# A change to a kernel

A Trainium2 kernel in raw Bass. Each change is traced through the code before it is run; then its result is given, and at the end why.

## The inputs

The reference program's inputs, by name, type and shape:

~~~text
L0_attn_x: float32 [4, 1024, 512]
L0_attn_Wq: float32 [512, 512]
L0_attn_Wk: float32 [512, 512]
L0_attn_Wv: float32 [512, 512]
L0_attn_Wo: float32 [512, 512]
L0_attn_rms_w: float32 [512]
L0_ffn_W_syn: float32 [2048, 512]
L0_ffn_b_syn: float32 [2048]
L0_ffn_W_out: float32 [512, 2048]
L0_ffn_b_out: float32 [512]
L0_ffn_gamma: float32 [512]
L0_ffn_beta: float32 [512]
~~~

## The kernel

This version passes the check below. Parts that the changes do not touch are left out, as marked.

~~~python
from contextlib import ExitStack
import concourse.bass as bass
from concourse import mybir
F32 = mybir.dt.float32
F16 = mybir.dt.float16
BF16 = mybir.dt.bfloat16
I32 = mybir.dt.int32
ALU = mybir.AluOpType
ACT = mybir.ActivationFunctionType
AX = mybir.AxisListType
P = 128
E = 512
H, DH = 16, 32
# ... lines 14 to 16 left out
NB = N // P
# ... lines 18 to 34 left out
def build(nc, x, Wq, Wk, Wv, Wo, rms_w, W_syn, b_syn, W_out, b_out, gamma, beta,
          t_rot, t_dmask, t_qdec, t_kdec, t_rc, t_keep, t_ident, t_iota, out):
    ctx = ExitStack()
    with ctx:
# ... lines 39 to 77 left out
        Pr = sb("Pr", [P, 2, 4, P], F32)
        unused = Pr.rearrange("p r j c -> p (r j c)").bitcast(F16)
        pair_c = sb("pair_c", [P, 2 * E], F32)
        rt = pair_c[:, 0:E]
        vd = pair_c[:, E:2 * E]
        hl = sb("hl", [P, 2, N], F16)
        xrn = sb("xrn", [P, RING, 2, E], F32)
        xr, xn = xrn[:, :, 0, :], xrn[:, :, 1, :]
        xhl = sb("xhl", [P, 2, E], F16)
        xT = sb("xT", [P, 2, 2 * KB, P], F16)
        pair_a = sb("pair_a", [P, 2 * E], F32)
        aT = pair_a[:, 0:E].rearrange("p (g c) -> p g c", g=HG)
        sq = pair_a[:, E:2 * E].rearrange("p (g c) -> p g c", g=HG)
        weighed = [Pr[:, 0], Pr[:, 1], aT, sq]
        state = sb("state", [P, P], F32)
        kvs = sb("kvs", [P, P], F32)
        pair_b = sb("pair_b", [P, 2 * E], F32)
        y, o = pair_b[:, 0:E], pair_b[:, E:2 * E]
        cand = sb("cand", [P, 2, SEGS * 8], F32)
        top = sb("top", [P, RANKS], F32)
        sel = sb("sel", [P, RANKS], F32)
        st6 = sb("st6", [P, 2, 6], F32)
        seed6 = sb("seed6", [P, 4, 6], F32)
        c = sb("c", [P, 64], F32)
        names = {}
        def col(name, n=1):
            k = names.setdefault(name, sum(m for m in widths.values()))
            widths.setdefault(name, n)
            return c[:, k:k + n]
        widths = {}
        mv, ve, r256, nm = col("mv", 2), col("ve"), col("r256"), col("nm")
        mvD, veD, rD = col("mvD", 2), col("veD"), col("rD")
        mrD = col("mrD")
        veR, rstdR = col("veR"), col("rstdR")
        evenR, backR, unitsR = (col(k) for k in ("evenR", "backR", "unitsR"))
        mhalf, half = col("mhalf"), col("half")
        xsum, xmean, xvar, eps_x = (col(k) for k in ("xsum", "xmean", "xvar", "eps_x"))
        ysum, ymean, yvar, eps_y = (col(k) for k in ("ysum", "ymean", "yvar", "eps_y"))
        none_left, crowded = col("none_left"), col("crowded")
        nt0, nt1, pre, nt2, t2 = (col(k) for k in ("nt0", "nt1", "pre", "nt2", "t2"))
        s1, s2, s3, rank, val, m8, fail, thr = (col(k) for k in ("s1", "s2", "s3", "rank", "val", "m8", "fail", "thr"))
        ndh, noff, vq = col("ndh"), col("noff"), col("vq")
        gs, so, ppp = col("gs"), col("so"), col("ppp")
        scale_syn, scale_out = col("scale_syn"), col("scale_out")
        fb8 = col("fb8", 8)
        tops = col("tops", 5)
        wo_back, wo_units, out_units = col("wo_back"), col("wo_units"), col("out_units")
        failed = fail.bitcast(BF16)[:, 0:1]
        failint = sb("failint", [P, 1], I32)
        pc = sb("pc", [P, 64], F32)
        rmsw = sb("rmsw", [P, KB], F32)
        syn_thr, out_thr = (pc[:, 21:22], pc[:, 22:23]), (pc[:, 46:47], pc[:, 47:48])
        bs16 = cand[:, 1, 0:N // P]
        halfrows = [m.bitcast(F16) for m in (pair_a, pair_b, pair_c)]
        signs_a, signs_b, _ = halfrows
        woutT32 = woutT.rearrange("p b n -> p (b n)").bitcast(F32)
        syn_in = [woutT32[:, 0:N], woutT32[:, N:2 * N], area1[:, 0:N], area1[:, N:2 * N]]
        out_in = [hl.rearrange("p a n -> p (a n)").bitcast(F32), area1[:, 3 * N:4 * N], syn_in[0], syn_in[1]]
        qkv_in = area2.rearrange("p (m b d) -> p m b d", m=3, b=KB)
        slot3, slot4 = (xrn[:, n].rearrange("p a n -> p (a n)").bitcast(F16) for n in (3, 4))
        syn_t = [hl[:, 0, :], hl[:, 1, :], slot3, unused]
        syn_other = [signs_a, signs_b, signs_a, slot4]
        out_t = [slot4, slot4, slot4, slot3]
        halves_3 = [ahl.rearrange("p a g c -> p (a g c)"), xhl.rearrange("p a n -> p (a n)")]
        proj = [pb("proj0"), pb("proj1")]
        rows4 = ctx.enter_context(nc.psum_tensor("rows4", [P, HG * 512], F32))[:]
        sbank = [rows4[:, i * 512:(i + 1) * 512] for i in range(HG)]
        p_av = sbank[3]
        p_ffn, p_wo = pb("p_ffn"), pb("p_wo")
        heads_out = rows4.rearrange("p (i n) -> p i n", i=HG)[:, :, 0:P]
        dmask4 = dmask.rearrange("p (b i) c -> p i b c", i=HG)
        flips = {1: [sbank[1], sbank[2], p_av, p_ffn], 3: [sbank[1], sbank[2], p_av, p_ffn]}
        x_flips = [[sbank[1], sbank[2]], [p_av, sbank[0]]]
        half_ffn = [p_ffn[:, 0:E // 2], p_av[:, 0:E // 2]]
        h_flips = [proj[0], proj[1], sbank[1], sbank[2]]
        rowsums = {"syn": p_wo[:, 8:12], "out": p_wo[:, 16:20]}
        S = {k: sem(k) for k in (
            *(f"{w}_loaded{q}" for w in ("syn", "out") for q in range(4)), *(f"qkv_loaded{m}" for m in range(3)),
            "synT0", "synT2", "syn_flip", "syn_flat1", "syn_flat3", "x_flip", *(f"outT{q}" for q in range(4)),
            "ident_loaded", "ident16_ready", "rot_loaded", "b_loaded", "bb_loaded", "rows_loaded", "tables_loaded", "dmask_loaded", "wo_loaded", "constants",
            "qkv_abs", "row_ready", "row_top", "row_all", "qkv_scale", "qkv_whi0", "qkv_whi1", "qkv_whi2", "qkv_wlo",
            "bsyn_max", "bout_ready", "syn_abs", "syn_absv", "syn_sum", "syn_thr", "syn_sign", "syn_tern",
            "out_abs", "out_sum", "out_mean", "out_thr", "out_sign", *(f"out_tern{q}" for q in range(4)), "gb_scale", "gb_ready", "wo_scaled", "wo_abs", "wo_factor", "wo_high", "wo_low", "spread", "spread_root",
            "x_loaded0", "x_loaded1", "ln_stat", "r256_ready", "nm_ready", "xn_ready", "xh_ready", "xl_ready", "xT_ready",
            "qkv_done", "z_done", "qkv_out", "z_out", "rot_step", "vd_ready", "beta_added", "xnb_ready",
            "qT_joined", "qTd_ready", "qk_hi", "qk_lo", "qST", "kST", "scores_done", "P_ready", "inter_done", "av_done",
            "aT_ready", "units_ready", "wo_seeded", "ffn_seeded", "diag_ready", "factors_spread", "an_ready", "ah_ready", "al_ready", "sq_ready", "kv_done", "ss_done", "veR_ready", "rstdR_ready", "even_ready", "rest_step", "row_units", "wo_done", "att_added",
            "sq_sum", "kvs_ready", "state_ready",
            "guess_step", "guess_ready", "sum1", "sum2", "sum3", "nt_step", "w_out", "seg_done", "top_step",
            "hq_ready", "hq_flip", "hq_high", "hq_low", "half_stat", "t_ready", "fail_ready", "fail_all", "fail_count", "general", "thr_ready", "h_ready", "hi_ready", "lo_ready", "hiT", "loT",
            "ffn_done", "y_ready", "yst", "rD_ready", "yn_ready", "yg_ready", "out_ready", "out_stored", "seed", "passed")}
        block = ctx.enter_context(nc.Block())
        class Tile:
            def __init__(self, i, k):
                self.n = i * 2 + k
                self.par = k % 2
                self.half = i + k // 2
        def wait(eng, name, tile, per, n):
            value = tile.n * per + n
            if value <= 0:
                return
            eng.wait_ge(S[name], value)
        def carried(n):
            return n - (n + CHUNKS - 1) // CHUNKS
        def kept(n):
            return n - n // CHUNKS
        def scaled(n):
            return carried(n) - n // CHUNKS
        def wait_for(eng, name, value):
            if value > 0:
                eng.wait_ge(S[name], value)
        def has_state(t):
            return t.n % CHUNKS > 0
        def leaves_state(t):
            return t.n % CHUNKS < CHUNKS - 1
        def apart(eng):
            eng.sem_inc(S["passed"], 1)
        def slot(ring, t):
            return ring[:, t.n % RING, :]
        def run_steps(eng, step):
            for s in range(NT - 1):
                step(eng, s // 2, s % 2)
        def net(d):
            return slot(xn, d) if d.n >= NT - 3 else y
        def final(d):
            return slot(xn, d) if d.n >= NT - 3 else o
        def turn(b, n):
            return (0, 1, 3, 2)[n] if b.n == 0 else n
        T28, T29, T30, T31 = Tile(NT // 2 - 2, 0), Tile(NT // 2 - 2, 1), Tile(NT // 2 - 1, 0), Tile(NT // 2 - 1, 1)
        def stage(i, p, k):
            t = Tile(i, p + k)
            return t if 0 <= t.n < NT else None
        @block.sync
        def _(sp):
            def rows(vector, n):
                return vector.rearrange("(a n) -> a n", a=1).broadcast_to([P, n])
            def load(dst, src, name):
# ... lines 215 to 223 left out
            def load_wo():
                for k in range(4):
                    for chunks, first in ((slice(k, 4), 32 * k), (slice(0, k), P * (4 - k))):
                        n = chunks.stop - chunks.start
                        if n:
                            rows32 = slice(32 * k, 32 * k + 32)
                            load(wo_in[rows32, chunks, :], bass.AP(Wo.tensor, first * E, [[E, 32], [160 * E, n], [1, E]]), "wo_loaded")
                            weights = bass.AP(rms_w.tensor, first % P * KB + first // P, [[KB, 32], [32 * KB + 1, n]])
                            sp.dma_start(rmsw[rows32, chunks], weights,
# ... lines 233 to 329 left out
        def _(act):
# ... lines 331 to 409 left out
            def state_scaled(t):
                wait_for(act, "state_ready", kept(t.n))
# ... lines 412 to 414 left out
                for g in range(HG):
                    head = slice(g * DH, (g + 1) * DH)
                    nc.scalar.activation(kvs[:, head], state[:, head], ACT.Copy,
                                         scale=rc[:, t.n % CHUNKS, g:g + 1]).then_inc(S["kvs_ready"], 1)
            def search_begun(t):
                wait(act, "guess_ready", t, 1, 1)
                nc.scalar.activation(pre, nt0, ACT.Identity, bias=noff).then_inc(S["nt_step"], 1)
# ... lines 422 to 503 left out
            def first_count(t):
                wait(act, "guess_ready", t, 1, 1)
                wait(act, "z_out", t, 4, 4)
                wait(act, "av_done", t, 1, 0)
                nc.scalar.activation(unused, z[:, t.par, :], ACT.Sign, bias=nt0, accum_out=s1).then_inc(S["sum1"], 1)
# ... lines 509 to 528 left out
            def attention_out(t):
# ... lines 530 to 533 left out
                nc.scalar.activation(sq, heads_out, ACT.Square).then_inc(S["sq_ready"], 1)
# ... lines 535 to 650 left out
        def _(pool):
# ... lines 652 to 655 left out
            nc.gpsimd.memset(state, 0.0).then_inc(S["constants"], 1)
# ... lines 657 to 665 left out
            def biases(a):
                wait(pool, "xl_ready", a, 1, 1)
                nc.gpsimd.tensor_tensor(slot(xn, a), slot(xn, a), boutx, ALU.add).then_inc(S["xnb_ready"], 1)
                if a.n == 0:
                    nc.gpsimd.tensor_tensor(slot(xr, a), slot(xr, a), bet, ALU.add).then_inc(S["beta_added"], 1)
# ... lines 671 to 682 left out
            def rotary_added(b):
# ... lines 684 to 686 left out
                nc.gpsimd.tensor_tensor(q4[:, :, :, 0:8], q4[:, :, :, 0:8], r4, ALU.add).then_inc(S["rot_step"], 1)
# ... lines 688 to 694 left out
            def q_joined(t):
                wait(pool, "qST", t, 16, 16)
                wait_for(pool, "inter_done", carried(t.n))
                nc.gpsimd.tensor_tensor(qTd, qkT[:, 0, 0], qkT[:, 0, 1], ALU.add).then_inc(S["qT_joined"], 1)
            def v_decayed(t):
# ... lines 700 to 703 left out
                nc.gpsimd.tensor_tensor(vd.rearrange("p (h e) -> p h e", h=H),
                                        v[:, t.par, :].rearrange("p (h e) -> p h e", h=H),
                                        kdec.unsqueeze(2).to_broadcast([P, H, DH]), ALU.mult).then_inc(S["vd_ready"], 1)
# ... lines 707 to 727 left out
            def root_of_squares(u):
                wait(pool, "veR_ready", u, 1, 1)
                nc.gpsimd.tensor_tensor(rstdR, veR, mhalf, ALU.pow).then_inc(S["rstdR_ready"], 1)
# ... lines 731 to 744 left out
            def squares_added(t):
                wait(pool, "sq_ready", t, 1, 1)
                nc.gpsimd.tensor_tensor(sq[:, 0:2, :], sq[:, 0:2, :], sq[:, 2:4, :], ALU.add).then_inc(S["sq_sum"], 1)
                wait(pool, "sq_sum", t, 2, 1)
                nc.gpsimd.tensor_tensor(sq[:, 0, :], sq[:, 0, :], sq[:, 1, :], ALU.add).then_inc(S["sq_sum"], 1)
# ... lines 750 to 752 left out
            def out_added(d):
# ... lines 754 to 757 left out
                nc.gpsimd.tensor_tensor(final(d), net(d), slot(xr, d), ALU.add).then_inc(S["out_ready"], 1)
            def out_threshold():
                pool.wait_ge(S["out_mean"], 1)
                nc.gpsimd.tensor_scalar(out_thr[0], scale_out, 1e-8, 0.5, ALU.add, ALU.mult).then_inc(S["out_thr"], 1)
# ... lines 762 to 834 left out
        def _(pe):
# ... lines 836 to 858 left out
            def syn_flipped(q):
                for g in range(4):
                    if q == 3:
                        pe.wait_ge(S["syn_flat1"], g + 1)
                    for k in range(KB):
                        at = slice(g * E + k * P, g * E + (k + 1) * P)
                        for n, signs in enumerate((syn_other[q], syn_t[q])):
                            pe.wait_ge(S["syn_sign"], q - 1 + n + 1)
                            last = nc.tensor.matmul(flips[q][g][:, k * P:(k + 1) * P], signs[:, at], ident16,
                                                    start=n == 0, stop=n == 1)
                    last.then_inc(S["syn_flip"], 1)
            def x_flipped(a):
                for l, name in enumerate(("xh_ready", "xl_ready")):
                    wait(pe, name, a, 1, 1)
                    for k in range(KB):
                        last = nc.tensor.matmul(x_flips[a.n][l][:, k * P:(k + 1) * P], xhl[:, l, k * P:(k + 1) * P],
                                                ident16, start=True, stop=True)
                    last.then_inc(S["x_flip"], 1)
            def projection(b, n, between=None):
                if n == 0:
                    wait(pe, "xT_ready", b, 16, 16)
                if b.n < 2 and (b.n, n) in after:
                    pe.wait_ge(S[after[b.n, n][0]], after[b.n, n][1])
                elif n < 2:
                    wait(pe, "z_out", b, 4, n - 1)
                elif n < 5:
                    wait(pe, "qkv_out", b, 3, n - 1)
                else:
                    wait(pe, "z_out", b, 4, turn(b, n - 3) - 1)
                if n < 3:
                    halves = ((0, 0), (1, 0), (0, 1)) if b.n == 0 else ((0, 0), (0, 1), (1, 0))
                    terms = [(k, l, w) for l, w in halves for k in range(KB)] if b.n == 0 else [
                        (k, l, w) for k in range(KB) for l, w in halves]
                    pairs = [(k + KB * l, wqkv[:, w, k, n * E:(n + 1) * E]) for k, l, w in terms]
                else:
                    pairs = [(k, wsynT[:, 4 * (n - 3):4 * (n - 2), k % KB, :]) for k in range(2 * KB)]
                if b.n == 0 and n < 3:
                    pe.wait_ge(S[f"qkv_whi{n}"], 1)
                elif b.n == 0:
                    if n in (3, 5):
                        pe.wait_ge(S[f"synT{n - 3}"], 16)
                    else:
                        pe.wait_ge(S["syn_flat1" if n == 4 else "syn_flat3"], 4)
                bank = proj[(b.par + (n if n < 3 else 3 + turn(b, n - 3))) % 2]
                for m, (k, w) in enumerate(pairs):
                    if b.n == 0 and n < 3 and m == 2 * KB:
                        if between:
                            between()
                        pe.wait_ge(S["qkv_wlo"], n + 1)
                    last = nc.tensor.matmul(bank, xT[:, b.par, k, :], w, start=m == 0, stop=m == len(pairs) - 1)
                last.then_inc(S["qkv_done" if n < 3 else "z_done"], 1)
            def prologue():
                first, second = Tile(0, 0), Tile(0, 1)
                pe.wait_ge(S["ident_loaded"], 16)
                pe.wait_ge(S["constants"], 7)
                pe.wait_ge(S["ident16_ready"], 1)
                x_flipped(first)
                row_flipped(0)
                row_spread(0)
                row_flipped(1)
                row_spread(1)
                def third_row():
                    row_flipped(2)
                    row_spread(2)
                projection(first, 0, third_row)
                x_flipped(second)
                projection(first, 1)
                row_flipped(3)
                projection(first, 2)
                projection(second, 0)
                sums_spread("syn")
                projection(second, 1)
                pe.wait_ge(S["syn_thr"], 1)
                row_spread(3)
                syn_flipped(1)
                projection(second, 2)
                projection(first, 3)
                syn_flipped(3)
                projection(first, 4)
                projection(first, 6)
                row_flipped(4)
                projection(first, 5)
                row_spread(4)
            def rows32(n):
                return slice(32 * n, 32 * n + 32)
            def head_out(b, i):
                return sbank[i][rows32((i - b) % 4), 0:P]
            def scores(t):
                wait(pe, "qST", t, 16, 16)
                wait(pe, "kST", t, 16, 16)
                wait(pe, "sq_ready", t, 1, 0)
                wait_for(pe, "state_ready", kept(t.n))
                wait(pe, "veR_ready", t, 1, 0)
                wait(pe, "fail_count", t, 1, 0)
                wait(pe, "an_ready", t, 1, 0)
                for b in range(HG):
                    for l, m in ((0, 0), (0, 1), (1, 0)):
                        for i in range(HG):
                            last = nc.tensor.matmul(sbank[i][:, b * P:(b + 1) * P], qkT[rows32(i), 1, l, b, :],
                                                    qkT[rows32(i), 0, m, b, :], start=l + m == 0, stop=l == 1)
                last.then_inc(S["scores_done"], 1)
            def values(t):
                wait(pe, "P_ready", t, 4, 4)
                for b in range(HG):
                    for i in range(HG):
                        h = 4 * b + i
                        last = nc.tensor.matmul(head_out(b, i), v[:, t.par, h * DH:(h + 1) * DH], weighed[i][:, b, :],
                                                start=not has_state(t), stop=True, skip_group_check=True)
                last.then_inc(S["av_done"], 1)
            def earlier_values(t):
                wait_for(pe, "qTd_ready", carried(t.n + 1))
                wait_for(pe, "state_ready", kept(t.n))
                wait(pe, "P_ready", t, 4, 4)
                for b in range(HG):
                    for i in range(HG):
                        last = nc.tensor.matmul(head_out(b, i), state[rows32(i), b * DH:(b + 1) * DH], qTd[rows32(i), b, :],
                                                start=True, stop=False, skip_group_check=True)
                last.then_inc(S["inter_done"], 1)
            def state_added(t):
                wait_for(pe, "vd_ready", kept(t.n + 1))
                wait(pe, "sq_ready", t, 1, 1)
                for h in range(H):
                    b, i = h // 4, h % 4
                    last = nc.tensor.matmul(sbank[2][rows32(i), b * DH:(b + 1) * DH],
                                            qk[:, t.par, E + h * DH:E + (h + 1) * DH],
                                            vd[:, h * DH:(h + 1) * DH], start=True, stop=True)
                last.then_inc(S["kv_done"], 1)
            def failures(u):
                wait(pe, "fail_ready", u, 1, 1)
                wait(pe, "sq_ready", u, 1, 1)
                nc.tensor.matmul(sbank[1][:, 0:1], ones16, failed, start=True, stop=True).then_inc(S["fail_all"], 1)
            def factors_spread(u):
                wait(pe, "diag_ready", u, 1, 1)
                nc.tensor.matmul(sbank[2][:, P:2 * P], ones16, diag, start=True, stop=True).then_inc(S["factors_spread"], 1)
            def network_high(d, between=None, at=10):
                wait(pe, "hiT", d, 16, 16)
                wait(pe, "ffn_seeded", d, 1, 0)
                for k in range(NB):
                    if k == at and between:
                        between()
                    nc.tensor.matmul(p_ffn, hT[:, k, :], woutT[:, k, :], start=False, stop=False, skip_group_check=True)
            def first_network(u):
                d = Tile(0, 0)
                wait(pe, "hiT", d, 16, 16)
                for q in (0, 2, 3):
                    pe.wait_ge(S[f"outT{q}"], 16)
                for k in range(2 * NB):
                    if k == 6:
                        squares_summed(u)
                    if k == 7:
                        failures(u)
                    if k == NB:
                        wait(pe, "loT", d, 16, 16)
                    for cols in (slice(0, P), slice(2 * P, E)):
                        nc.tensor.matmul(p_ffn[:, cols], hT[:, k, :], woutT[:, k % NB, cols],
                                         start=k == 0 and cols.start == 0, stop=False, skip_group_check=True)
                pe.wait_ge(S["outT1"], 16)
                for k in range(2 * NB):
                    last = nc.tensor.matmul(p_ffn[:, P:2 * P], hT[:, k, :], woutT[:, k % NB, P:2 * P],
                                            start=False, stop=k == 2 * NB - 1, skip_group_check=True)
                last.then_inc(S["ffn_done"], 1)
            def network_low(d, between=None):
                wait(pe, "loT", d, 16, 16)
                for k in range(NB):
                    if k == 4 and between:
                        between()
                    last = nc.tensor.matmul(p_ffn, hT[:, NB + k, :], woutT[:, k, :], start=False, stop=k == NB - 1,
                                            skip_group_check=True)
                last.then_inc(S["ffn_done"], 1)
            def attention_projected(u, between=None):
                wait(pe, "ah_ready", u, 1, 1)
                if u.n == 0:
                    pe.wait_ge(S["wo_low"], 1)
                    pe.wait_ge(S["out_mean"], 1)
                wait(pe, "wo_seeded", u, 1, 0)
                terms = [(l, w, g) for l, w in ((0, 0), (0, 1), (1, 0)) for g in range(HG)]
                for m, (l, w, g) in enumerate(terms):
                    if l and g == 0 and between:
                        between()
                    if l and g == 0:
                        wait(pe, "al_ready", u, 1, 1)
                    last = nc.tensor.matmul(p_wo, ahl[:, l, g, :], wo[:, w, g, :], start=m == 0 and u.n == 0,
                                            stop=m == len(terms) - 1, skip_group_check=True)
                last.then_inc(S["wo_done"], 1)
            def squares_summed(t):
                wait(pe, "sq_sum", t, 2, 2)
                nc.tensor.matmul(sbank[0][:, 0:1], sq[:, 0, :], ones[:, 0:1], start=True, stop=True).then_inc(S["ss_done"], 1)
            def step(pe, i, p):
                b, t, u, d = (stage(i, p, k) for k in (1, 0, -1, -2))
                if u and u.n == 0:
                    failures(u)
                if d and d.n == 0:
                    first_network(u)
                elif d:
                    network_high(d, lambda: failures(u))
                    network_low(d)
                if b.n > 1:
                    if t.n > 2:
                        factors_spread(u)
                    for n in range(3):
                        projection(b, n)
                        if n == 0 and t.n <= 2:
                            factors_spread(u)
                scores(t)
                projection(b, 3)
                if t.n == 0:
                    sums_spread("out")
                if u:
                    attention_projected(u)
                projection(b, 4)
                if has_state(t):
                    earlier_values(t)
                values(t)
                projection(b, 5)
                if leaves_state(t):
                    state_added(t)
                projection(b, 6)
                if t.n != 1:
                    squares_summed(t)
            def last_failures():
                wait(pe, "fail_ready", T31, 1, 1)
                wait(pe, "veR_ready", T31, 1, 1)
                nc.tensor.matmul(sbank[0][:, 1:2], ones16, failed, start=True, stop=True).then_inc(S["fail_all"], 1)
            def last_sums():
                wait(pe, "sq_ready", T31, 1, 1)
                factors_spread(T31)
            def last_flipped(q):
                pe.wait_ge(S["hq_ready"], q + 1)
                wait(pe, "z_out", T31, 4, 4)
                wait(pe, "P_ready", T31, 4, 4)
                for k in range(4):
                    last = nc.tensor.transpose(h_flips[q][:, k * P:(k + 1) * P],
                                               z[:, 1, (4 * q + k) * P:(4 * q + k + 1) * P], ident)
                last.then_inc(S["hq_flip"], 1)
            def last_network(q, name):
                pe.wait_ge(S[name], q + 1)
                wait(pe, "y_ready", T31, 1, 0)
                at = NB if name == "hq_low" else 0
                for k in range(4 * q, 4 * q + 4):
                    for l in range(2):
                        network_half(at, k, l)
            def network_half(at, k, l):
                return nc.tensor.matmul(half_ffn[l], hT[:, at + k, :], woutT[:, k, l * E // 2:(l + 1) * E // 2],
                                        start=at + k == 0, stop=at + k == 2 * NB - 1)
            def last_halves():
                pe.wait_ge(S["hq_low"], 4)
                for l in range(2):
                    for at in (0, NB):
                        for k in range(NB - 4, NB):
                            last = network_half(at, k, l)
                    last.then_inc(S["ffn_done"], 1)
            def last_steps():
                network_high(T29, lambda: failures(T30))
                network_low(T29)
                factors_spread(T30)
                scores(T31)
                attention_projected(T30)
                earlier_values(T31)
                values(T31)
                network_high(T30, lambda: squares_summed(T31), 11)
                last_failures()
                network_low(T30, last_sums)
                attention_projected(T31, lambda: last_flipped(0))
                last_flipped(1)
                last_network(0, "hq_high")
                last_network(0, "hq_low")
                last_network(1, "hq_high")
                last_flipped(2)
                last_network(1, "hq_low")
                last_flipped(3)
                last_network(2, "hq_high")
                last_network(2, "hq_low")
                last_halves()
            prologue()
            run_steps(pe, step)
            last_steps()
        @block.vector
        def _(dve):
            done = [0]
            def then(ins):
                done[0] += 1
                ins.then_inc(S["seed"], 1)
                dve.wait_ge(S["seed"], done[0])
            def pow2(dst, src):
# ... lines 1143 to 1181 left out
            def wo_factor():
# ... lines 1183 to 1186 left out
                then(nc.vector.tensor_scalar(wo_back, pc[:, 60:61], 1.0 / (AS * WS), None, ALU.mult))
# ... lines 1188 to 1201 left out
            def mean_abs(w, c1, scale, thr):
# ... lines 1203 to 1205 left out
                then(nc.vector.tensor_scalar(thr[0], scale, 1e-8, 0.5, ALU.add, ALU.mult))
                nc.vector.tensor_scalar(thr[1], thr[0], -1.0, None, ALU.mult).then_inc(S[f"{w}_thr"], 1)
                dve.wait_ge(S[f"{w}_thr"], 1)
            def syn_weights():
# ... lines 1210 to 1213 left out
                then(nc.vector.scalar_tensor_tensor(pc[:, 42:43], scale_syn, float(E), p_wo[:, 3:4], ALU.mult, ALU.add))
# ... lines 1215 to 1225 left out
            def row_stats(a):
# ... lines 1227 to 1231 left out
                nc.vector.tensor_scalar(ve, mv[:, 1:2], LN_EPS, 1.0 / (XS * XS), ALU.add, ALU.mult).then_inc(S["ln_stat"], 2)
# ... lines 1233 to 1235 left out
            def z_chunk(b, n):
# ... lines 1237 to 1239 left out
                nc.vector.scalar_tensor_tensor(z[:, b.par, n * 512:(n + 1) * 512], proj[(b.par + 3 + turn(b, n)) % 2], gs,
                                               gb[:, n * 512:(n + 1) * 512], ALU.mult, ALU.add).then_inc(S["z_out"], 1)
# ... lines 1242 to 1244 left out
            def prologue():
# ... lines 1246 to 1249 left out
                row_shift(first)
                row_stats(second)
                for l in range(2):
                    dve.wait_ge(S["x_flip"], l + 1)
                    nc.vector.tensor_copy(xT[:, 0, KB * l:KB * (l + 1), :].rearrange("p k t -> p (k t)"),
                                          x_flips[0][l]).then_inc(S["xT_ready"], 8)
                wait(dve, "xh_ready", first, 1, 1)
                row_shift(second)
                qkv_weights()
                syn_weights()
                dve.wait_ge(S["tables_loaded"], 5 * 16)
                dve.wait_ge(S["gb_ready"], 1)
                for n in (0, 1, 3, 2):
                    z_chunk(first, n)
                    wait(dve, "z_out", first, 4, turn(first, n) + 1)
                    then(nc.vector.bn_stats(seed6[:, n, :], z[:, 0, n * 512:(n + 1) * 512]))
                    if n == 3:
                        row_topped(4)
                then(nc.vector.bn_aggr(pc[:, 50:52], seed6))
                nc.vector.tensor_scalar(pc[:, 52:53], pc[:, 51:52], 1e-30, None, ALU.max).then_inc(S["spread"], 1)
                dve.wait_ge(S["spread_root"], 1)
                then(nc.vector.tensor_scalar(ndh, pc[:, 55:56], -0.5 / 359.4, None, ALU.mult))
                then(nc.vector.tensor_scalar(noff, pc[:, 55:56], -0.5 / 359.4 * (N - 2 * (TOPK - AIM)), None, ALU.mult))
                then(nc.vector.tensor_scalar(pc[:, 56:57], pc[:, 50:51], -1.0, None, ALU.mult))
                nc.vector.scalar_tensor_tensor(nt0, pc[:, 55:56], -1.2816, pc[:, 56:57], ALU.mult,
                                               ALU.add).then_inc(S["guess_ready"], 1)
                wo_factor()
            def wo_high():
                dve.wait_ge(S["wo_factor"], 1)
                nc.vector.tensor_scalar(wo[:, 0], wo_in, pc[:, 58:59], None, ALU.mult).then_inc(S["wo_high"], 1)
            def wo_low():
                dve.wait_ge(S["wo_high"], 1)
                dve.wait_ge(S["wo_factor"], 1)
                nc.vector.scalar_tensor_tensor(wo[:, 1], wo_in, pc[:, 58:59], wo[:, 0], ALU.mult,
                                               ALU.subtract).then_inc(S["wo_low"], 1)
            def ternary_of_signs(q, n):
                dve.wait_ge(S["out_sign"], n)
                if q < 3:
                    nc.vector.tensor_tensor(out_t[q], out_t[q], signs_b, ALU.add).then_inc(S[f"out_tern{q}"], 1)
                else:
                    for l in range(2):
                        part = out_t[q][:, l * N // 2:(l + 1) * N // 2]
                        nc.vector.tensor_tensor(part, part, halves_3[l], ALU.add).then_inc(S["out_tern3"], 1)
            def probs(t, i):
                wait(dve, "scores_done", t, 1, 1)
                if i < 2:
                    wait(dve, *(("sum2", t, 1, 1) if t.n == NT - 1 else ("sum3", t, 1, 1)))
                else:
                    wait(dve, "al_ready", t, 1, 0)
                    wait(dve, "ss_done", t, 1, 0)
                nc.vector.scalar_tensor_tensor(weighed[i], sbank[i].rearrange("p (b c) -> p b c", b=HG), ppp, dmask4[:, i],
                                               ALU.mult, ALU.mult).then_inc(S["P_ready"], 1)
            def attention_added(u):
                wait(dve, "wo_done", u, 1, 1)
                if u.n == 0:
                    wait(dve, "beta_added", u, 1, 1)
                nc.vector.scalar_tensor_tensor(slot(xr, u), p_wo, backR, slot(xr, u), ALU.mult,
                                               ALU.add).then_inc(S["att_added"], 1)
            def even_factor(u):
                wait(dve, "rstdR_ready", u, 1, 1)
                nc.vector.tensor_scalar(evenR.bitcast(I32), rstdR.bitcast(I32), 0x7F800000, None,
                                        ALU.bitwise_and).then_inc(S["even_ready"], 1)
            def row_factors(u):
                wait(dve, "even_ready", u, 1, 1)
                nc.vector.reciprocal(backR, evenR).then_inc(S["rest_step"], 1)
                wait(dve, "rest_step", u, 2, 1)
                if u.n == 0:
                    dve.wait_ge(S["wo_factor"], 1)
                nc.vector.scalar_tensor_tensor(backR, rstdR, backR, wo_back, ALU.mult, ALU.mult).then_inc(S["rest_step"], 1)
                wait(dve, "rest_step", u, 2, 2)
                nc.vector.reciprocal(unitsR, backR).then_inc(S["row_units"], 1)
            def attention_normalised(u):
                wait(dve, "factors_spread", u, 1, 1)
                wait(dve, "aT_ready", u, 1, 1)
                spread = sbank[2][:, P:2 * P].unsqueeze(1).to_broadcast([P, HG, P])
                nc.vector.scalar_tensor_tensor(aT, spread, AS, aT, ALU.mult, ALU.mult).then_inc(S["an_ready"], 1)
            def segments(t, k):
                wait(dve, "w_out", t, 1, 1)
                wait(dve, "top_step", t, 12, 0)
                for n in range(4 * k, 4 * k + 4):
                    nc.vector.max(cand[:, 0, 8 * n:8 * n + 8], masked[:, n * SEG:(n + 1) * SEG]).then_inc(S["seg_done"], 1)
            def flags(u, counted):
                wait(dve, "fail_all", u, 1, 1)
                nc.vector.tensor_copy(failint[0:1, 0:1], counted).then_inc(S["fail_count"], 1)
            def state_moved(u):
                wait_for(dve, "kv_done", kept(u.n + 1))
                kp = keep[:, u.n % CHUNKS:u.n % CHUNKS + 1]
                if not has_state(u):
                    nc.vector.tensor_scalar(state, sbank[2][:, 0:P], kp, None, ALU.mult).then_inc(S["state_ready"], 1)
                    return
                wait_for(dve, "kvs_ready", HG * scaled(u.n + 1))
                nc.vector.scalar_tensor_tensor(state, sbank[2][:, 0:P], kp, kvs, ALU.mult, ALU.add).then_inc(S["state_ready"], 1)
            def mean_square(u):
                wait(dve, "ss_done", u, 1, 1)
                nc.vector.tensor_scalar(veR, sbank[0][:, 0:1], 1.0 / E, LN_EPS, ALU.mult, ALU.add).then_inc(S["veR_ready"], 1)
            def threshold(u):
                wait(dve, "fail_count", u, 1, 1)
                missed = dve.value_load(failint[0:1, 0:1])
                with dve.If(missed > 0):
                    wait(dve, "seg_done", u, 16, 16)
                    nc.vector.tensor_copy(masked, z[:, u.par, :]).then_inc(S["general"], 1)
                    with dve.Fori(0, TOPK // 8) as r:
                        dve.wait_ge(S["general"], u.n * FB + r * 2 + 1)
                        apart(dve)
                        nc.vector.max(fb8, masked).then_inc(S["general"], 1)
                        dve.wait_ge(S["general"], u.n * FB + r * 2 + 2)
                        apart(dve)
                        nc.vector.match_replace(masked, fb8, masked, -BIG).then_inc(S["general"], 1)
                    dve.wait_ge(S["general"], u.n * FB + FB - 2)
                    apart(dve)
                    nc.vector.max(fb8, masked).then_inc(S["general"], 1)
                    dve.wait_ge(S["general"], u.n * FB + FB - 1)
                    nc.vector.tensor_copy(val, fb8[:, TOPK % 8 - 1:TOPK % 8]).then_inc(S["general"], 1)
                with dve.Else():
                    dve.sem_inc(S["general"], FB)
                dve.wait_ge(S["general"], u.n * FB + FB)
                nc.vector.tensor_scalar(thr, val, 0.0, None, ALU.max).then_inc(S["thr_ready"], 1)
            def next_guess(u):
                nc.vector.tensor_scalar(vq, val, -0.25, None, ALU.mult).then_inc(S["guess_step"], 1)
                wait(dve, "guess_step", u, 1, 1)
                nc.vector.scalar_tensor_tensor(nt0, nt0, 0.75, vq, ALU.mult, ALU.add).then_inc(S["guess_ready"], 1)
            def hidden(u, dst):
                wait(dve, "thr_ready", u, 1, 1)
                nc.vector.scalar_tensor_tensor(dst, z[:, u.par, :], thr, z[:, u.par, :], ALU.is_ge,
                                               ALU.mult).then_inc(S["h_ready"], 1)
            def network_out(d):
                wait(dve, "ffn_done", d, 1, 1)
                if d.n == 0:
                    wait(dve, "xnb_ready", d, 1, 1)
                if d.n < NT - 3:
                    wait(dve, "out_ready", d, 1, 0)
                if d.n == 0:
                    dve.wait_ge(S["out_tern1"], 1)
                wait(dve, "yst", d, 4, 0)
                nc.vector.scalar_tensor_tensor(net(d), p_ffn, so, slot(xn, d), ALU.mult, ALU.add,
                                               accum_out=ysum).then_inc(S["y_ready"], 1)
            def below(t):
                wait(dve, "nt_step", t, 5, 5)
                if t.n == 0:
                    dve.wait_ge(S["wo_low"], 1)
                nc.vector.scalar_tensor_tensor(masked, z[:, t.par, :], t2, z[:, t.par, :], ALU.is_le,
                                               ALU.mult).then_inc(S["w_out"], 1)
            def selection(t, between=None):
                wait(dve, "sum3", t, 1, 1)
                nc.vector.tensor_scalar(rank, s3, -0.5, TOPK - N / 2, ALU.mult, ALU.add).then_inc(S["top_step"], 1)
                wait(dve, "seg_done", t, 16, 16)
                nc.vector.tensor_reduce(m8, cand[:, 0, :].rearrange("p (s k) -> p s k", k=8)[:, :, 7], AX.X,
                                        ALU.max).then_inc(S["top_step"], 1)
                for r in range(RANKS // 8):
                    if r == 2 and between:
                        between()
                    nc.vector.max(top[:, 8 * r:8 * r + 8], cand[:, r % 2, :]).then_inc(S["top_step"], 1)
                    if r < RANKS // 8 - 1:
                        wait(dve, "top_step", t, 12, 3 + 2 * r)
                        nc.vector.match_replace(cand[:, (r + 1) % 2, :], top[:, 8 * r:8 * r + 8], cand[:, r % 2, :],
                                                -BIG).then_inc(S["top_step"], 1)
                        wait(dve, "top_step", t, 12, 4 + 2 * r)
                wait(dve, "top_step", t, 12, 9)
                nc.vector.scalar_tensor_tensor(sel, iota, rank, top, ALU.is_equal, ALU.mult,
                                               accum_out=val).then_inc(S["top_step"], 1)
                wait(dve, "top_step", t, 12, 10)
                nc.vector.tensor_scalar(none_left, val, 0.0, None, ALU.is_le).then_inc(S["top_step"], 1)
                nc.vector.tensor_scalar(crowded, m8, val, None, ALU.is_gt).then_inc(S["top_step"], 1)
                wait(dve, "top_step", t, 12, 12)
                nc.vector.tensor_scalar(failed, none_left, crowded, None, ALU.max).then_inc(S["fail_ready"], 1)
            def initial_step():
                t, b, a = Tile(0, 0), Tile(0, 1), Tile(1, 0)
                row_stats(a)
                wo_high()
                row_shift(a)
                wo_low()
                below(t)
                segments(t, 0)
                segments(t, 1)
                dve.wait_ge(S["dmask_loaded"], 16)
                probs(t, 0)
                probs(t, 1)
                z_chunk(b, 0)
                probs(t, 2)
                probs(t, 3)
                segments(t, 2)
                ternary_of_signs(2, 2)
                z_chunk(b, 1)
                segments(t, 3)
                ternary_of_signs(3, 5)
                selection(t)
                z_chunk(b, 2)
            def following_step():
                t, b, a, u = Tile(0, 1), Tile(1, 0), Tile(1, 1), Tile(0, 0)
# ... lines 1439 to 1463 left out
            def step(dve, i, p):
# ... lines 1465 to 1473 left out
                flags(u, sbank[1][0:1, 0:1])
# ... lines 1475 to 1511 left out
            def last_steps():
# ... lines 1513 to 1515 left out
                flags(T30, sbank[1][0:1, 0:1])
# ... lines 1517 to 1538 left out
                flags(T31, sbank[0][0:1, 1:2])
# ... lines 1540 to 1550 left out
                last = net(T31)
                dve.wait_ge(S["xnb_ready"], 2)
                for l in range(2):
                    part = last[:, l * E // 2:(l + 1) * E // 2]
                    wait(dve, "ffn_done", T31, 1, l + 1)
                    nc.vector.scalar_tensor_tensor(part, half_ffn[l], so, part, ALU.mult, ALU.add).then_inc(S["y_ready"], 1)
# ... lines 1557 to 1562 left out
                nc.vector.tensor_scalar(veD, mvD[:, 1:2], LN_EPS * XS * XS, None, ALU.add).then_inc(S["half_stat"], 1)
                nc.vector.scalar_tensor_tensor(last, last, mvD[:, 0:1], gam, ALU.subtract, ALU.mult).then_inc(S["t_ready"], 1)
# ... lines 1565 to 1567 left out
                nc.vector.scalar_tensor_tensor(last, last, rD, slot(xr, T31), ALU.mult, ALU.add).then_inc(S["out_ready"], 1)
# ... lines 1569 to 1573 left out
def tables():
    import numpy as np
    f = np.float32
    freq = (f(1.0 / 1024.0) ** np.linspace(0.0, 1.0, DH // 4, dtype=f)).astype(f)
# ... lines 1578 to 1587 left out
    qdec = np.repeat(rg.T, DH, axis=0)[:, :, None] ** (i[None, None, :] + 1.0)
    kdec = r[None, :] ** (127.0 - i[:, None])
    keep = np.tile((np.arange(CHUNKS) < CHUNKS - 1).astype(f), (P, 1))
    rc = keep[:, :, None] * np.repeat(rg.T ** 128.0, DH, axis=0)[:, None, :]
# ... lines 1592 to 1617 left out
~~~

## The check

Each version is built for the chip and then run in the instruction-level simulator with its race detector on. The run must end, and the outputs must be finite and agree with the reference within bounds. A version can fail by a data race, a semaphore race, a deadlock, NaN or inf, wrong values, a read of memory that it has not written, or a refusal by the build. The simulator fills memory that was never written with NaN and refuses most reads of bytes that still belong to an earlier tile.

## Change 1, to the kernel above

~~~diff
--- before.py
+++ after.py
@@ -144,6 +144,7 @@
         sbank = [rows4[:, i * 512:(i + 1) * 512] for i in range(HG)]
         p_av = sbank[3]
         p_ffn, p_wo = pb("p_ffn"), pb("p_wo")
+        state_sum = sbank[2][:, 2 * P:3 * P]
         heads_out = rows4.rearrange("p (i n) -> p i n", i=HG)[:, :, 0:P]
         dmask4 = dmask.rearrange("p (b i) c -> p i b c", i=HG)
         flips = {1: [sbank[1], sbank[2], p_av, p_ffn], 3: [sbank[1], sbank[2], p_av, p_ffn]}
@@ -976,10 +977,9 @@
                 last.then_inc(S["inter_done"], 1)
             def state_added(t):
                 wait_for(pe, "vd_ready", kept(t.n + 1))
-                wait(pe, "sq_ready", t, 1, 1)
                 for h in range(H):
                     b, i = h // 4, h % 4
-                    last = nc.tensor.matmul(sbank[2][rows32(i), b * DH:(b + 1) * DH],
+                    last = nc.tensor.matmul(state_sum[rows32(i), b * DH:(b + 1) * DH],
                                             qk[:, t.par, E + h * DH:E + (h + 1) * DH],
                                             vd[:, h * DH:(h + 1) * DH], start=True, stop=True)
                 last.then_inc(S["kv_done"], 1)
@@ -1069,9 +1069,9 @@
                 if has_state(t):
                     earlier_values(t)
                 values(t)
-                projection(b, 5)
                 if leaves_state(t):
                     state_added(t)
+                projection(b, 5)
                 projection(b, 6)
                 if t.n != 1:
                     squares_summed(t)
@@ -1335,10 +1335,10 @@
                 wait_for(dve, "kv_done", kept(u.n + 1))
                 kp = keep[:, u.n % CHUNKS:u.n % CHUNKS + 1]
                 if not has_state(u):
-                    nc.vector.tensor_scalar(state, sbank[2][:, 0:P], kp, None, ALU.mult).then_inc(S["state_ready"], 1)
+                    nc.vector.tensor_scalar(state, state_sum, kp, None, ALU.mult).then_inc(S["state_ready"], 1)
                     return
                 wait_for(dve, "kvs_ready", HG * scaled(u.n + 1))
-                nc.vector.scalar_tensor_tensor(state, sbank[2][:, 0:P], kp, kvs, ALU.mult, ALU.add).then_inc(S["state_ready"], 1)
+                nc.vector.scalar_tensor_tensor(state, state_sum, kp, kvs, ALU.mult, ALU.add).then_inc(S["state_ready"], 1)
             def mean_square(u):
                 wait(dve, "ss_done", u, 1, 1)
                 nc.vector.tensor_scalar(veR, sbank[0][:, 0:1], 1.0 / E, LN_EPS, ALU.mult, ALU.add).then_inc(S["veR_ready"], 1)
~~~

### Trace

1. The hunks, in order.
   - Hunk 1 names `state_sum = sbank[2][:, 2 * P:3 * P]`, columns 256 to 383 of the PSUM bank behind `sbank[2]`.
   - Hunk 2 removes `wait(pe, "sq_ready", t, 1, 1)` from `state_added` and points its 16 matmuls at `state_sum`.
   - Hunk 3 issues `state_added(t)` straight after `values(t)`, before `projection(b, 5)`.
   - Hunk 4 makes both forms of `state_moved` on the vector engine read `state_sum`.

2. Shapes and bounds. `sbank[2]` is 512 fp32 wide, 2 KiB, one bank. For h = 0, b = 0 and i = 0: rows 0:32, bank columns 256:288. For h = 7, b = 1 and i = 3: rows 96:128, columns 288:320. For h = 15, b = 3 and i = 3: rows 96:128, columns 352:384. All 128 by 128 elements are written before `kv_done`. Both new reads are [128, 128] with one PSUM input, which is legal on the vector engine. No never-written byte is read.

3. Does another PE write destroy `state_sum` before it is moved? `scores` writes `sbank[i][:, b * P:(b + 1) * P]`, and b = 2 covers columns 256:384. It first waits for `state_ready` at `kept(t.n)`. For t.n = 1 that is 1, set by the move of tile 0. `factors_spread` writes columns 128:256 and clears written-bits, but the Trainium skill's PSUM page says such a clear leaves data alone. The bytes survive.

4. Can `start=True` in `state_added` spoil the head outputs? `values` and, with state, `earlier_values` are issued in full before it on the same queue. The TensorE page states that matmuls start and complete in program order. No accumulation into columns 0:128 of bank 2 remains open, so the cleared bits harm nothing.

5. Does the move close a cycle? `state_added` waits only for `vd_ready` at `kept(t.n + 1)`: 1 for tile 0, 2 for tile 1. The printed part of `v_decayed` reads `v` and `kdec`; its waits are left out. Nothing printed makes it depend on `projection(b, 5)`. `kv_done` still rises once per tile that leaves state, so `state_moved` finds its counts. No deadlock follows from the printed lines.

6. What did the removed wait protect? ScalarE runs `nc.scalar.activation(sq, heads_out, ACT.Square).then_inc(S["sq_ready"], 1)`. `heads_out` is columns 0:128 of all four banks on all partitions, so it includes bank 2. Formerly PE waited for `sq_ready` at t.n + 1, for tile 0 the value 1, before touching bank 2 again. Byte overlap with columns 0:128 is now gone. Is disjointness by columns enough? The PSUM page says it is not: a TensorE write and a ScalarE read in one bank and one 32-partition quadrant collide even at disjoint columns, without arbitration.

7. Does something else still order the two? Tile 0: `values` ends and raises `av_done` to 1. The Square consumes the head outputs completed there; the start of `attention_out` is left out. PE then passes `vd_ready` and writes bank 2, quadrants 0 to 3. Its own queue holds no wait on `sq_ready` between `values` and these matmuls. `vd_ready` is raised by a multiply independent of attention output, though an unseen pool wait could precede it. The later `squares_summed` does follow the Square, through `sq_sum`, but comes after `state_added`. A middle tile such as 5 repeats this with `P_ready` 24 and `sq_ready` 6. The last of every `CHUNKS` tiles skips `state_added`, and T31 never reaches it.

8. A second consequence. `kv_done` no longer implies that the Square is over. `state_moved` waits for `kv_done`, plus `kvs_ready` with state, and reads bank 2 on all partitions. It can therefore overlap ScalarE reading bank 2, if no omitted line precedes it. The PSUM page counts read against read by two engines as a collision too.

9. Other orderings that travelled with the wait: `failures` keeps its own `sq_ready` wait, `scores` asks for `sq_ready` at t.n, and `squares_summed` follows `sq_sum`. These stay closed. No semaphore gained or lost an increment.

10. Weighing: sizes, accumulation, data lifetime and counts close. What stays open is TensorE writing `state_sum` against ScalarE reading `heads_out` in bank 2, from tile 0 onward, with `state_moved` behind it as a second conflict. Wrong values would only be a later result. The forecast is a PSUM bank conflict; the residual doubt is an omitted wait behind `vd_ready`.

Verdict before the run: it fails with a data race (chance of passing: 14 in 100).

### Result

The version failed with a data race.

~~~text
PsumBankConflict: PSUM bank conflict (core 0): Activation READ(rows4) and the earlier PE WRITE(rows4) both use PSUM bank 4, partitions 0-31, and nothing orders them: the earlier instruction is PE instruction #289 and engine Activation is only synchronized with PE instructions through #276.
Prior Instruction I-5118 :  PE Matmult out=[dt.float32@rows4_set+1376:[[2048, 32], [1, 32]]] in=[dt.float32@pair_c_set+896:[[1024, 128], [1, 32]], dt.float32@area2_set+896:[[6144, 128], [1, 32]]] start_tensor_calc=True stop_tensor_calc=True tile_size=(128, 32) tile_position=(0, 0) 
Current Instruction I-843 : ACT Activation wait:S[av_done]>=1 out=[dt.float32@pair_a_set:[[1024, 128], [1, 512]]] in=[dt.float32@rows4_set:[[2048, 128], [512, 4], [1, 128]], 0, 1, 0] func=ActivationFunctionType.Copy  update:S[aT_ready]++1
~~~

## Why change 1 failed

Another version passed the same check. Against the failing version (the hunks that bear on the fault; 2 others are left out):

~~~diff
--- before.py
+++ after.py
@@ -144,7 +144,6 @@
         sbank = [rows4[:, i * 512:(i + 1) * 512] for i in range(HG)]
         p_av = sbank[3]
         p_ffn, p_wo = pb("p_ffn"), pb("p_wo")
-        state_sum = sbank[2][:, 2 * P:3 * P]
         heads_out = rows4.rearrange("p (i n) -> p i n", i=HG)[:, :, 0:P]
         dmask4 = dmask.rearrange("p (b i) c -> p i b c", i=HG)
         flips = {1: [sbank[1], sbank[2], p_av, p_ffn], 3: [sbank[1], sbank[2], p_av, p_ffn]}
@@ -977,9 +976,10 @@
                 last.then_inc(S["inter_done"], 1)
             def state_added(t):
                 wait_for(pe, "vd_ready", kept(t.n + 1))
+                wait(pe, "sq_ready", t, 1, 1)
                 for h in range(H):
                     b, i = h // 4, h % 4
-                    last = nc.tensor.matmul(state_sum[rows32(i), b * DH:(b + 1) * DH],
+                    last = nc.tensor.matmul(sbank[2][rows32(i), b * DH:(b + 1) * DH],
                                             qk[:, t.par, E + h * DH:E + (h + 1) * DH],
                                             vd[:, h * DH:(h + 1) * DH], start=True, stop=True)
                 last.then_inc(S["kv_done"], 1)
@@ -1069,9 +1069,9 @@
                 if has_state(t):
                     earlier_values(t)
                 values(t)
+                projection(b, 5)
                 if leaves_state(t):
                     state_added(t)
-                projection(b, 5)
                 projection(b, 6)
                 if t.n != 1:
                     squares_summed(t)
@@ -1335,10 +1335,10 @@
                 wait_for(dve, "kv_done", kept(u.n + 1))
                 kp = keep[:, u.n % CHUNKS:u.n % CHUNKS + 1]
                 if not has_state(u):
-                    nc.vector.tensor_scalar(state, state_sum, kp, None, ALU.mult).then_inc(S["state_ready"], 1)
+                    nc.vector.tensor_scalar(state, sbank[2][:, 0:P], kp, None, ALU.mult).then_inc(S["state_ready"], 1)
                     return
                 wait_for(dve, "kvs_ready", HG * scaled(u.n + 1))
-                nc.vector.scalar_tensor_tensor(state, state_sum, kp, kvs, ALU.mult, ALU.add).then_inc(S["state_ready"], 1)
+                nc.vector.scalar_tensor_tensor(state, sbank[2][:, 0:P], kp, kvs, ALU.mult, ALU.add).then_inc(S["state_ready"], 1)
             def mean_square(u):
                 wait(dve, "ss_done", u, 1, 1)
                 nc.vector.tensor_scalar(veR, sbank[0][:, 0:1], 1.0 / E, LN_EPS, ALU.mult, ALU.add).then_inc(S["veR_ready"], 1)
~~~

The rule comes from the message and the PSUM page. Accesses by two engines to one bank and quadrant must be ordered, even at disjoint columns.

The reader is the ScalarE Copy into `pair_a`, which waits on `av_done` >= 1. The writer is a `state_added` matmul for tile 0. Its offset 1376 = 2 * 512 + 352, so it writes `sbank[2]`, columns 352:384, quadrant 0. That is b = 3, i = 0, h = 12, and the input offset 896 = 512 + 12 * 32 agrees.

ACT is synchronised through #276. If that is the last `values` matmul, h = 12 is 277 + 12 = #289, as reported. The change put `state_added` directly after `values` and deleted `wait(pe, "sq_ready", t, 1, 1)`. Column separation orders nothing.

The restored wait cures the race. `sq_ready` is raised by the Square, and ScalarE's queue is strict FIFO. That the Copy precedes the Square rests on a left-out line of `attention_out`. Returning `projection(b, 5)` to its place puts no printed wait on ScalarE before `state_added`, and returning to columns 0:P is not what orders the pair.

A chip would be harmed when the two overlap. The page measures TensorE write with ScalarE read on one bank and quadrant as `PSUM_COLLISION`, status 1004, with wrong data for the reader. This kernel was not run on a chip.

The trace in hindsight. The forecast was right. Steps 6 and 7 decided it: the wait was gone and the columns share a bank and quadrant. 

Step 6 chose the Square, the only printed ScalarE reader of that bank. The reported reader is the Copy raising `aT_ready`, in left-out lines. The bank and the missing wait are the same.

Step 7's doubt about a wait behind `vd_ready` is settled: the PE write came before the Copy, and the message says that nothing orders them. Step 5 rested on left-out waits in `v_decayed`. Its `kept` values, and tile 5 leaving state in step 7, need `CHUNKS`, which is not printed.

Step 8's second conflict, `state_moved` against the ScalarE read, was not run to a report. The passing version lacks it, since `kv_done` again follows `sq_ready`.

To carry over. When a PSUM result moves to free columns of a bank and a wait is dropped as no longer needed, check every other engine's access to that bank and 32-partition quadrant, since disjoint columns do not replace the wait.
